# A change to a kernel

A Trainium2 kernel in Tile. Each change is traced through the code before it is run; then its result is given, and at the end why.

## The inputs

The reference program's inputs, by name, type and shape:

~~~text
x: float32 [6250, 256]
src: int32 [100000]
dst: int32 [100000]
edge_weight: float32 [100000]
L0_gnn_W0: float32 [256, 256]
L0_gnn_b0: float32 [256]
L0_gnn_g0: float32 [256]
L0_gnn_beta0: float32 [256]
L0_gnn_W1: float32 [256, 256]
L0_gnn_b1: float32 [256]
L0_gnn_g1: float32 [256]
L0_gnn_beta1: float32 [256]
L0_ffn_Wr: float32 [256, 8]
L0_ffn_br: float32 [8]
L0_ffn_ln_g: float32 [8, 256]
L0_ffn_ln_b: float32 [8, 256]
L0_ffn_W1: float32 [8, 256, 1024]
L0_ffn_b1: float32 [8, 1024]
L0_ffn_W2: float32 [8, 1024, 256]
L0_ffn_b2: float32 [8, 256]
L1_gnn_W_self: float32 [256, 256]
L1_gnn_b_self: float32 [256]
L1_gnn_W_msg: float32 [256, 256]
L1_gnn_b_msg: float32 [256]
L1_gnn_ln_gamma: float32 [256]
L1_gnn_ln_beta: float32 [256]
L1_ffn_attention_mask: float32 [8, 1, 1, 512]
L1_ffn_wr: float32 [256, 1]
L1_ffn_br: float32 [1]
L1_ffn_w1: float32 [256, 1024]
L1_ffn_b1: float32 [1024]
L1_ffn_w2: float32 [1024, 256]
L1_ffn_b2: float32 [256]
~~~

## The kernel

This version passes the check below. Parts that the changes do not touch are left out, as marked.

~~~python
from contextlib import ExitStack
import concourse.bass as bass
import concourse.tile as tile
from concourse import mybir
F32 = mybir.dt.float32
F16 = mybir.dt.float16
I32 = mybir.dt.int32
AF = mybir.ActivationFunctionType
OP = mybir.AluOpType
AX = mybir.AxisListType
PSUM = bass.MemoryType.PSUM
N = 6250
D = 256
E = 100000
P = 128
# ... lines 16 to 30 left out
TB = 256
# ... lines 32 to 50 left out
class K:
    def __init__(self, ctx, tc, A):
        self.ctx, self.tc, self.nc, self.A = ctx, tc, tc.nc, A
    def pool(self, name, bufs=1, psum=False):
        if psum:
            return self.tc.tile_pool(name=name, bufs=bufs, space=PSUM)
        return self.tc.tile_pool(name=name, bufs=bufs)
# ... lines 58 to 93 left out
    def norm0(self):
# ... lines 95 to 97 left out
        G = JG
        for g in range(NB // G):
            xb = self.wk.tile([P, G, D], F32, name="xb", bufs=2)
# ... lines 101 to 110 left out
            xf = self.wk.tile([P, G, D], F32, name="xf", bufs=2)
# ... lines 112 to 126 left out
        nc.vector.tensor_scalar(edge, self.jblk, float(P), None, op0=OP.mult)
# ... lines 128 to 248 left out
    def p4_pools(self, ctx):
        self.pa = ctx.enter_context(self.pool("pa", 2, True))
        self.p4 = ctx.enter_context(self.pool("p4", 1, True))
        self.px = ctx.enter_context(self.pool("px4", 1, True))
        self.pf = ctx.enter_context(self.pool("pf", 2, True))
        self.py = ctx.enter_context(self.pool("py", 1, True))
        self.wr = ctx.enter_context(self.pool("wr", 1))
        self.w4 = ctx.enter_context(self.pool("w4", 1))
    def build(self, i, g):
# ... lines 258 to 261 left out
        at = self.wa.tile([P, JG, SB], F16, name="at")
        for t in range(JG):
            if t % 2 == 0:
                p = self.pt.tile([P, 2, SB], F32, name="pa")
            s = self.wa.tile([P, SB], F16, name="sm", bufs=SMB)
# ... lines 267 to 299 left out
    def linear(self, uT, W, brow):
        nc = self.nc
        ph = self.px.tile([P, D], F32, name="ph")
        nc.tensor.matmul(ph, self.ones, brow, start=True, stop=False)
        for k in range(2):
            for a, b in ((0, 0), (0, 1), (1, 0)):
                nc.tensor.matmul(ph, uT[:, a, k, :], W[:, k, b, :], start=False, stop=(k == 1 and a == 1))
        return ph
    def stats(self, ph, eps):
# ... lines 309 to 311 left out
        nc.vector.bn_stats(st, ph)
# ... lines 313 to 353 left out
    def layer_b(self):
        nc = self.nc
        ats = {}
        def load(m):
            if m < NI * NJG:
                i, g = divmod(m, NJG)
                at = self.wa.tile([P, JG, SB], F16, name="at2", bufs=5)
# ... lines 361 to 377 left out
    def post_a(self, blk, acc):
# ... lines 379 to 395 left out
        ph = self.linear(uT, self.W0, self.b0)
        yield
        t, mv = self.stats(ph, EPS * (SX * SW) ** 2)
# ... lines 399 to 403 left out
        nc.vector.tensor_scalar(hn, ph, mv[:, 0:1], rs, op0=OP.subtract, op1=OP.mult)
# ... lines 405 to 415 left out
    def post_b(self, blk, acc):
# ... lines 417 to 432 left out
        ph = self.linear(uT, self.W1, self.b1)
        yield
        t, mv = self.stats(ph, EPS * (SX * SW) ** 2)
# ... lines 436 to 440 left out
        nc.vector.tensor_scalar(hn, ph, mv[:, 0:1], rs, op0=OP.subtract, op1=OP.mult)
# ... lines 442 to 450 left out
        nc.sync.dma_start(self.X1F[rows, :], x1)
# ... lines 452 to 483 left out
        rf = wp.tile([P, ROW // 2], F32, name="row", bufs=3)
# ... lines 485 to 513 left out
        pi = wp.tile([P, 2], I32, name="pi", bufs=3)
# ... lines 515 to 526 left out
    def expert_bias(self, pool, ps):
        nc, A = self.nc, self.A
        lb = pool.tile([P, NE, 2], F32, name="elb", bufs=1)
        nc.sync.dma_start(lb, A["elb"])
        b1 = pool.tile([P, NE, 8], F32, name="eb1", bufs=1)
        nc.sync.dma_start(b1, A["eb1"])
        bo = pool.tile([P, NE, 8], F32, name="ebo", bufs=1)
# ... lines 534 to 536 left out
        for e in range(NE):
            f = pool.tile([P, 2, HID], F32, name="ebw", bufs=2)
            nc.sync.dma_start(f, A["ew1"][e].rearrange("(k p) h -> p k h", p=P))
            pb = ps.tile([P, 8], F32, name="pb", bufs=1)
# ... lines 541 to 617 left out
    def experts(self):
        nc, tc = self.nc, self.tc
        W, XR, XT, HH, IDX, WT = {}, {}, {}, {}, {}, {}
        def load(b):
# ... lines 622 to 625 left out
            XR[b] = self.wx.tile([P, 2, ROW // 2], F32, name="xrw", bufs=4)
            nc.sync.dma_start(XR[b], self.PERM[bass.ds(r, TB), :].rearrange("(m p) c -> p m c", p=P))
            for n, (o, m) in enumerate(((0, WC1), (WC1, WCOL))):
                w = self.wx.tile([P, (m - o) // 2], F32, name=f"wt{n}", bufs=3)
                W[b, n] = w.bitcast(F16)
                nc.sync.dma_start(w, self.WPK[bass.ds(e, 1), :, o // 2:m // 2].rearrange("e p c -> p (e c)"))
        def turn(b):
# ... lines 633 to 642 left out
            XT[b] = self.wx.tile([P, 2, 2, TB], F16, name="xT", bufs=2)
# ... lines 644 to 650 left out
            WT[b] = self.wx.tile([P, 2], F32, name="wtok", bufs=3)
# ... lines 652 to 656 left out
            IDX[b] = self.wx.tile([P, 2], I32, name="ti", bufs=3)
            nc.vector.tensor_scalar(IDX[b], z, -1.0, None, op0=OP.add)
        def hidden(b):
            w = W[b, 0]
            bias = w[:, 4 * HID:WC1].bitcast(F32)
            HH[b] = self.wx.tile([P, 2, 8, TB], F16, name="hh", bufs=2)
            for c in range(0, 8, 2):
                ph = self.ph.tile([P, 2, TB], F32, name="ph")
                hf = self.wx.tile([P, 2, TB], F32, name="hf", bufs=3)
                for d in range(2):
                    n = 0
                    for k in range(2):
                        for a, q in ((0, 0), (0, 1), (1, 0)):
                            o = (k * 2 + q) * HID + (c + d) * P
                            nc.tensor.matmul(ph[:, d, :], w[:, o:o + P], XT[b][:, a, k, :], start=(n == 0), stop=(n == 5))
                            n += 1
                for d in range(2):
                    nc.scalar.activation(hf[:, d, :], ph[:, d, :], AF.Gelu, bias=bias[:, c + d:c + d + 1],
# ... lines 675 to 677 left out
        def out(b):
            w, hh = W[b, 1], HH[b]
            for m in range(2):
                py = self.py.tile([P, D], F32, name="py")
# ... lines 682 to 687 left out
                y = self.wx.tile([P, D], F32, name="yo", bufs=4)
                nc.vector.tensor_scalar(y, py, WT[b][:, m:m + 1], 1.0 / SW, op0=OP.mult, op1=OP.mult)
                nc.gpsimd.indirect_dma_start(
                    out=self.X1F, out_offset=bass.IndirectOffsetOnAxis(ap=IDX[b][:, m:m + 1], axis=0),
# ... lines 692 to 751 left out
    def norm2(self):
        nc = self.nc
        self.wk = self.w2
        for g in range(NB // JG):
            rows = slice(g * JG * P, (g + 1) * JG * P)
            xb = self.w2.tile([P, JG, D], F32, name="xb2", bufs=3)
            nc.sync.dma_start(xb, self.X1F[rows, :].rearrange("(c p) f -> p c f", p=P))
# ... lines 759 to 761 left out
                nc.vector.bn_stats(st[:, c, :], xb[:, c, :])
                nc.vector.bn_aggr(mv[:, c, :], st[:, c, :])
            rs = self.w2.tile([P, JG], F32, name="rs2")
            self.rsqrt(rs, mv[:, :, 1], JG, EPS, SX)
            nm = self.w2.tile([P, JG], F32, name="nm2")
            nc.vector.scalar_tensor_tensor(nm, mv[:, :, 0], -1.0, rs, op0=OP.mult, op1=OP.mult)
            xf = self.w2.tile([P, JG, D], F32, name="xf2", bufs=2)
            for c in range(JG):
                nc.scalar.activation(xf[:, c, :], xb[:, c, :], AF.Identity, bias=nm[:, c:c + 1], scale=rs[:, c:c + 1])
            nc.scalar.dma_start(self.XN2[rows, :].rearrange("(c p) f -> p c f", p=P), xf)
    @staticmethod
    def chunk_range(j):
        import math
        per = E * P / N
        def slack(m):
            t = min(max(m * P / N, 0.0), 1.0)
            return 4.2 * math.sqrt(E * t * (1 - t)) + 32
        lo = max(0, math.floor((per * j - slack(j)) / P))
        hi = min(C2, math.ceil((per * (j + 1) + slack(j + 1)) / P))
        return lo, hi
    def flag2(self, pool, ps):
        nc = self.nc
        rng = [self.chunk_range(j) for j in range(NB)]
        lo = pool.tile([P, C2], F32, name="clo")
        hi = pool.tile([P, C2], F32, name="chi")
        runs = []
        for c in range(C2):
            js = [j for j in range(NB) if rng[j][0] <= c < rng[j][1]]
            v = (js[0] * P, (js[-1] + 1) * P)
            assert js == list(range(js[0], js[-1] + 1))
            if runs and runs[-1][2] == v:
                runs[-1][1] = c + 1
            else:
                runs.append([c, c + 1, v])
        for a, b, v in runs:
            nc.gpsimd.memset(lo[:, a:b], float(v[0]))
            nc.gpsimd.memset(hi[:, a:b], float(v[1]))
        pad = pool.tile([P, C2], F32, name="cpad")
        nc.vector.tensor_scalar(pad, self.dstf, float(FAR), None, op0=OP.is_equal)
        nc.vector.tensor_tensor(lo, self.dstf, lo, op=OP.is_ge)
        nc.vector.tensor_tensor(hi, self.dstf, hi, op=OP.is_lt)
        nc.vector.tensor_mul(lo, lo, hi)
        nc.vector.tensor_add(lo, lo, pad)
        c = pool.tile([P, 1], F32, name="fc2")
        nc.vector.tensor_reduce(c, lo, op=OP.add, axis=AX.X)
        ch = pool.tile([P, 1], F16, name="fh2")
        nc.vector.tensor_copy(ch, c)
        pf = ps.tile([P, 1], F32, name="pc")
        nc.tensor.matmul(pf, self.ones, ch, start=True, stop=True)
        self.fl2 = self.cp.tile([P, 1], I32, name="fl2")
        nc.vector.tensor_scalar(self.fl2, pf, float(C2 * P), None, op0=OP.is_equal)
    def rsq(self, out, v, n):
        nc = self.nc
        i = self.w4.tile([P, n], I32, name=f"rqi{n}")
        nc.vector.tensor_scalar(i, v.bitcast(I32), 1, None, op0=OP.arith_shift_right)
        yield 1
        nc.vector.tensor_scalar(i, i, -1.0, float(0x5F3759DF), op0=OP.mult, op1=OP.add)
        nc.vector.tensor_scalar(v, v, -0.5, None, op0=OP.mult)
        yield 1
        y = i.bitcast(F32)
        s = self.w4.tile([P, n], F32, name=f"rqs{n}")
        for _ in range(3):
            nc.vector.tensor_mul(s, y, y)
            yield 1
            nc.vector.tensor_mul(s, s, v)
            yield 1
            nc.vector.scalar_tensor_tensor(out, s, 1.5, y, op0=OP.add, op1=OP.mult)
            yield 1
            y = out
    def acquire(self, name):
        while name in self.locks:
            yield 1
        self.locks.add(name)
    def at(self, todo, n, gen):
        todo.setdefault(n, []).append(gen)
    def tick(self, todo, n):
        for gen in todo.pop(n, []):
            d = next(gen, None)
            if d:
                self.at(todo, n + d, gen)
    GS = [4] * 11 + [3, 2]
    def part4(self, agg=None):
        nc = self.nc
        self.locks = set()
        blocks = []
        for g, n in enumerate(self.GS):
            G = {"g": g, "n": n, "done": 0, "b0": sum(self.GS[:g])}
            blocks += [(G, q) for q in range(n)]
        if agg is not None:
            for j, (G, q) in enumerate(blocks):
                if q == 0:
                    gen = self.group(G)
                    next(gen)
                u = self.w4.tile([P, D], F32, name="u4", bufs=2)
                nc.sync.dma_start(u, agg[j * P:(j + 1) * P, 0:D])
                nc.vector.tensor_scalar(u, u, SU, None, op0=OP.mult)
                for _ in self.post2(G, q, u):
                    pass
                if q == G["n"] - 1:
                    for _ in gen:
                        pass
            for _ in self.select(self.w4, lambda: self.pa.tile([P, D], F32, name="pa4")[:, 0:64], lambda: True):
                pass
            return
        rng = [self.chunk_range(j) for j in range(NB)]
        raw, ring, todo = {}, {}, {}
        nxt = [0, 0]
        def gathers(upto):
            while nxt[0] < min(upto, C2):
                c = nxt[0]
                raw[c] = self.wr.tile([P, D], F32, name="raw", bufs=RAW)
                nc.gpsimd.indirect_dma_start(out=raw[c], out_offset=None, in_=self.XN2,
                                             in_offset=bass.IndirectOffsetOnAxis(ap=self.srci[:, c:c + 1], axis=0))
                nxt[0] += 1
        def weighted(upto):
            while nxt[1] < min(upto, C2):
                c = nxt[1]
                gathers(c + RAW)
                t, w, f = self.wr.tile([P, 2, D], F16, name="rows", bufs=RING), self.w8[:, c:c + 1], raw.pop(c)
                nc.scalar.activation(t[:, 0, :], f, AF.Copy, scale=w)
                nc.vector.scalar_tensor_tensor(t[:, 1, :], f, w, t[:, 0, :], op0=OP.mult, op1=OP.subtract)
                ring[c] = t
                nxt[1] += 1
        hot = {}
        def onehots():
            for j in range(NB):
                lo, hi = rng[j]
                dr = self.w4.tile([P, 32], F16, name="dr", bufs=3)
                nc.vector.tensor_scalar(dr[:, 0:hi - lo], self.dstf[:, lo:hi], float(-P * j), None, op0=OP.add)
                for c0 in range(lo, hi, OT):
                    T = min(OT, hi - c0)
                    d = self.w4.tile([P, P, OT], F16, name="d4", bufs=HOTS + 2)
                    nc.vector.tensor_tensor(d[:, :, 0:T], bc(dr[:, None, c0 - lo:c0 - lo + T], [P, P, T]),
                                            self.iotaO[:, :, 0:T], op=OP.is_equal)
                    hot[j, c0] = d
                    yield
        hots = onehots()
        for _ in range(HOTS):
            next(hots)
        n = 0
        weighted(rng[0][1])
        for j, (G, q) in enumerate(blocks):
            if q == 0:
                gen = self.group(G)
                next(gen)
            lo, hi = rng[j]
            nhi = rng[j + 1][1] if j + 1 < NB else C2
            pa = self.pa.tile([P, D], F32, name="pa4")
            end = n + hi - lo
            self.at(todo, n, self.post2(G, q, pa, hi - lo + 2))
            if q == G["n"] - 1:
                self.at(todo, end + 12, gen)
            for c in range(lo, hi):
                if (c - lo) % OT == 0:
                    next(hots, None)
                    d = hot.pop((j, c))
                weighted(hi + -(-(nhi - hi) * (c - lo + 1) // (hi - lo)))
                for a in range(2):
                    nc.tensor.matmul(pa, d[:, :, (c - lo) % OT], ring[c][:, a, :], start=(c == lo and a == 0),
                                     stop=(c == hi - 1 and a == 1))
                self.tick(todo, n)
                n += 1
        self.at(todo, n, self.select(self.w4, lambda: self.pa.tile([P, D], F32, name="pa4")[:, 0:64],
                                     lambda: all(G.get("ws") for G, q in blocks)))
        while todo:
            self.tick(todo, n)
            n += 1
    def post2(self, G, q, agg, wait=1):
        nc, w4 = self.nc, self.w4
        j = G["b0"] + q
        xu = w4.tile([P, 2, D], F32, name="xu4", bufs=3)
        nc.sync.dma_start(xu[:, 0, :], self.XN2[j * P:(j + 1) * P, :])
        yield wait
        nc.scalar.copy(xu[:, 1, :], agg)
        yield 3
        yield from self.acquire("px")
        pT = self.px.tile([P, 4, P], F32, name="pT")
        for k in range(4):
            nc.tensor.transpose(pT[:, k, :], xu[:, k // 2, k % 2 * P:k % 2 * P + P], self.identf)
        yield 3
        xT = w4.tile([P, 4, P], F32, name="xT4", bufs=2)
        nc.scalar.copy(xT, pT)
        self.locks.remove("px")
        yield 4
        if q == 0:
            yield from self.acquire("ph")
        ph = G["ph"][:, q, :]
        nc.tensor.matmul(ph, self.ones, self.b_sm, start=True, stop=False, skip_group_check=True)
        for k in range(4):
            nc.tensor.matmul(ph, xT[:, k, :], self.Wsm[:, k, :], start=False, stop=(k == 3), skip_group_check=True)
        yield 5
        nc.vector.bn_stats(G["st"][:, q, :], ph)
        yield 2
        nc.vector.bn_aggr(G["mv"][:, q, :], G["st"][:, q, :])
        G["done"] += 1
    def group(self, G):
        nc, w4 = self.nc, self.w4
        n, b0 = G["n"], G["b0"]
# ... lines 960 to 973 stand in the diff
        rs = w4.tile([P, 4], F32, name="r4")
        yield from self.rsq(rs[:, 0:n], v[:, 0:n], n)
        nm = w4.tile([P, 4], F32, name="nm4")
        nc.vector.scalar_tensor_tensor(nm[:, 0:n], G["mv"][:, 0:n, 0], -1.0, rs[:, 0:n], op0=OP.mult, op1=OP.mult)
        yield 2
        hn = w4.tile([P, 4, D], F32, name="hn4")
        for q in range(n):
            nc.scalar.activation(hn[:, q, :], G["ph"][:, q, :], AF.Identity, bias=nm[:, q:q + 1], scale=rs[:, q:q + 1])
            yield 1
        self.locks.remove("ph")
        yield 1
        for i in half:
# ... lines 986 to 991 stand in the diff
        st = w4.tile([P, 4, 6], F32, name="st5")
        mv = w4.tile([P, 4, 2], F32, name="mv5")
        for i in half:
            nc.vector.tensor_tensor(x2[:, i], x2[:, i], hn[:, i], op=OP.add)
            yield 2
        for q in range(n):
            nc.vector.bn_stats(st[:, q, :], x2[:, q, :])
            yield 1 + q % 2
        for q in range(n):
            nc.vector.bn_aggr(mv[:, q, :], st[:, q, :])
        yield 1
        s2 = 1.0 / (SX * SX)
        nc.vector.tensor_scalar(v[:, 0:n], mv[:, 0:n, 1], s2, EPS * s2, op0=OP.mult, op1=OP.add)
        yield 1
        rs = w4.tile([P, 4], F32, name="r5")
# ... lines 1007 to 1013 stand in the diff
            nc.scalar.activation(z[:, q, :], x2[:, q, :], AF.Identity, bias=nm[:, q:q + 1], scale=rs[:, q:q + 1])
            yield 1
        zh = w4.tile([P, 4, 2, D], F16, name="zh4", bufs=2)
        nc.scalar.copy(zh[:, 0:n, 0, :], zz)
        yield 2
        for i in half:
            nc.vector.tensor_tensor(zh[:, i, 1, :], z[:, i], zh[:, i, 0, :], op=OP.subtract)
            yield 2
        sc1 = w4.tile([P, D], F32, name="scr4")
        for q in range(n):
            nc.vector.scalar_tensor_tensor(sc1, z[:, q, :], 1.0 / SX, self.wrv, op0=OP.mult, op1=OP.mult,
                                           accum_out=self.ws[:, b0 + q:b0 + q + 1])
            yield 1 + q % 2
        nc.vector.tensor_scalar(self.ws[:, b0:b0 + n], self.ws[:, b0:b0 + n], self.brv[:, 0:1], None, op0=OP.add)
        wy = w4.tile([P, 4], F32, name="wy4", bufs=3)
        nc.vector.tensor_scalar(wy[:, 0:n], self.ws[:, b0:b0 + n], 1.0 / SW, None, op0=OP.mult)
# ... lines 1030 to 1036 stand in the diff
        nc.sync.dma_start(self.BASE[b0 * P:(b0 + n) * P, :].rearrange("(c p) f -> p c f", p=P), h)
        self.locks.remove("chain")
        zT = w4.tile([P, 2, 2, 4 * P], F16, name="zT4")
        yield from self.acquire("ffn")
        for q in range(0, n, 2):
            m = min(2, n - q)
            yield from self.acquire("px")
            pT = self.px.tile([P, 4, P], F32, name="pT").rearrange("p a b -> p (a b)").bitcast(F16)
            pT = pT.rearrange("p (a k c) -> p a k c", a=2, k=2)
            for e in range(m):
                for a in range(2):
                    for k in range(2):
                        nc.tensor.transpose(pT[:, a, k, e * P:(e + 1) * P], zh[:, q + e, a, k * P:(k + 1) * P], self.ident)
            yield 2
            nc.scalar.copy(zT[:, :, :, q * P:(q + m) * P], pT[:, :, :, 0:m * P])
            self.locks.remove("px")
            yield 1
        N4 = n * P
        hh = w4.tile([P, 2, 8, 4 * P], F16, name="hh4")
        for c in range(8):
            pf = self.pf.tile([P, 4 * P], F32, name="pf4")
            m = 0
            for k in range(2):
                for a, b in ((0, 0), (0, 1), (1, 0)):
                    nc.tensor.matmul(pf[:, 0:N4], self.F1[:, k, b, c * P:(c + 1) * P], zT[:, a, k, 0:N4],
                                     start=(m == 0), stop=(m == 5))
                    m += 1
                    if m == 3:
                        yield 2
            hf = w4.tile([P, 4 * P], F32, name="hf4", bufs=2)
            act = dict(bias=self.fb1[:, c:c + 1], scale=1.0 / sc)
            nc.scalar.activation(hf[:, 0:N4], pf[:, 0:N4], AF.Gelu_apprx_tanh, **act)
            nc.scalar.activation(hh[:, 0, c, 0:N4], pf[:, 0:N4], AF.Gelu_apprx_tanh, **act)
            nc.vector.tensor_sub(hh[:, 1, c, 0:N4], hf[:, 0:N4], hh[:, 0, c, 0:N4])
            yield 1
        yield 2
        for q in range(n):
            py = self.py.tile([P, D], F32, name="py4")
            nc.tensor.matmul(py, self.ones, self.fb2, start=True, stop=False)
            for c in range(8):
                for a, b in ((0, 0), (0, 1), (1, 0)):
                    nc.tensor.matmul(py, hh[:, a, c, q * P:(q + 1) * P], self.F2[:, c, b, :], start=False,
                                     stop=(c == 7 and a == 1))
                if c % 2:
                    yield 2
            y = w4.tile([P, D], F32, name="yw4", bufs=2)
            nc.scalar.activation(y, py, AF.Copy, scale=wy[:, q:q + 1])
            nc.sync.dma_start(self.YW[(b0 + q) * P:(b0 + q + 1) * P, :], y)
        self.locks.remove("ffn")
    def select(self, pool, psum, ready):
        nc = self.nc
        big = -3.0e38
        shl = pool.tile([P, 8, 15], I32, name="shl")
        i16 = pool.tile([P, 15], I32, name="si16")
        nc.gpsimd.iota(i16, pattern=[[1, 15]], base=1, channel_multiplier=0)
        for r in range(8):
            nc.vector.tensor_scalar(shl[:, r, :], i16, 28 - 4 * r, None, op0=OP.logical_shift_left)
        def to_float(bits, key, n):
            s = pool.tile([P, n], I32, name=f"sb{n}")
            nc.vector.tensor_scalar(s, key, 31, -1, op0=OP.arith_shift_right, op1=OP.bitwise_xor)
            nc.vector.tensor_scalar(s, s, -2 ** 31, None, op0=OP.bitwise_or)
            nc.vector.tensor_tensor(bits, s, key, op=OP.bitwise_xor)
        th0 = pool.tile([P, 15], I32, name="sth0")
        to_float(th0, shl[:, 0, :], 15)
        one = pool.tile([P, NB], F32, name="sone")
        nc.vector.memset(one, 1.0)
        v = pool.tile([P, 1], F32, name="sv")
        nc.vector.tensor_scalar(v, self.pidx, float(N - (NB - 1) * P), None, op0=OP.is_lt)
        nb = pool.tile([P, 1], F32, name="snb")
        nc.vector.tensor_scalar(nb, v, -big, big, op0=OP.mult, op1=OP.add)
        while not ready():
            yield 1
        w = pool.tile([P, NB], F32, name="sws")
        nc.vector.tensor_copy(w, self.ws)
        last = w[:, NB - 1:NB]
        nc.vector.tensor_scalar(last, last, v, nb, op0=OP.mult, op1=OP.add)
        kb = pool.tile([P, 1], I32, name="skb")
        full = [P, 15, NB]
        for r in range(8):
            sh = 28 - 4 * r
# ... lines 1117 to 1164 left out
    def finish(self, pool, out):
        nc = self.nc
        for g in range(NJG):
            rows = slice(g * JG * P, (g + 1) * JG * P)
            bs = pool.tile([P, JG, D], F32, name="bs", bufs=4)
            nc.scalar.dma_start(bs, self.BASE[rows, :].rearrange("(c p) f -> p c f", p=P))
            yw = pool.tile([P, JG, D], F32, name="yw", bufs=4)
# ... lines 1172 to 1237 left out
def body(tc, A):
    with ExitStack() as ctx:
# ... lines 1240 to 1246 left out
        dt("X1F", [NPAD + 2 * P, D], F32)
# ... lines 1248 to 1255 left out
        with ExitStack() as c1:
# ... lines 1257 to 1268 left out
            with k.pool("tw") as tw:
                k.W0 = k.lin_weights(big, tw, "w0t", SW)
                k.W1 = k.lin_weights(big, tw, "w1t", SW)
                k.b0 = k.row2(big, tw, ["b0"], SX * SW)
# ... lines 1273 to 1282 left out
                nc.sync.dma_start(k.X1F[NPAD:NPAD + 2 * P, :].rearrange("(p c) f -> p (c f)", p=P), z[:, 0:2 * D])
# ... lines 1284 to 1329 left out
        with ExitStack() as c1:
            b4 = k.b4 = c1.enter_context(k.pool("b4"))
            with ExitStack() as c2:
# ... lines 1333 to 1338 left out
                k.ph = c2.enter_context(k.pool("phx", 4, True))
# ... lines 1340 to 1357 left out
def layout(inputs):
# ... lines 1359 to 1374 left out
    for n in ("b0", "g0", "b1", "g1"):
# ... lines 1376 to 1397 left out
def kernel(**inputs):
    import numpy as _np
    import concourse.bacc as _bacc
    from concourse.bass_utils import run_bass_kernel_spmd as _run
# ... lines 1402 to 1412 left out
~~~

## The check

Each version is built for the chip and then run in the instruction-level simulator with its race detector on. The run must end, and the outputs must be finite and agree with the reference within bounds. A version can fail by a data race, a semaphore race, a deadlock, NaN or inf, wrong values, a read of memory that it has not written, or a refusal by the build. The simulator fills memory that was never written with NaN and refuses most reads of bytes that still belong to an earlier tile. Tile gives a tile its slot at its first write; tiles of one tag take their slots in the order in which the code first writes them, while other ready work may be reordered; a deadlock over slots is found when the kernel is built. The race detector takes semaphore waits and drains, with what follows from them, as order. Queue order serves between TensorE's matmuls and transposes, except in the row-tile case below; on another engine it does not order a compute instruction's write after an earlier compute instruction's read, whatever the distance. It also counts as data races, when nothing orders them, two engines on one PSUM bank and 32-partition quadrant, reads included; two matmuls from different row tiles of one tiling mode into one bank and quadrant; and two Pool instructions in which different Q7 cores both read or both write the same 16 partitions, the cores being counted from each operand's start partition. A wait on an engine's compute instruction covers its earlier compute instructions. Most reads of SBUF or PSUM bytes last written under another tensor's name are refused, padding included.

## Change 1, to the kernel above

~~~diff
--- before.py
+++ after.py
@@ -960,14 +960,14 @@
         G["ph"] = self.p4.tile([P, 4, D], F32, name="ph4")
         G["st"] = w4.tile([P, 4, 6], F32, name="st4")
         G["mv"] = w4.tile([P, 4, 2], F32, name="mv4")
-        x2 = w4.tile([P, 4, D], F32, name="x2g", bufs=2)
-        nc.sync.dma_start(x2[:, 0:n, :], self.X1F[b0 * P:(b0 + n) * P, :].rearrange("(c p) f -> p c f", p=P))
         yield
         half = [slice(q, min(q + 2, n)) for q in range(0, n, 2)]
         sc = SX * SW
         while G["done"] < n:
             yield 1
         yield from self.acquire("chain")
+        x2 = w4.tile([P, 4, D], F32, name="x2g")
+        nc.sync.dma_start(x2[:, 0:n, :], self.X1F[b0 * P:(b0 + n) * P, :].rearrange("(c p) f -> p c f", p=P))
         v = w4.tile([P, 4], F32, name="v4")
         nc.vector.tensor_scalar(v[:, 0:n], G["mv"][:, 0:n, 1], EPS * sc * sc, None, op0=OP.add)
         yield 1
@@ -986,6 +986,7 @@
             for w, op in ((self.gam, OP.mult), (self.bet, OP.add)):
                 nc.vector.tensor_tensor(hn[:, i], hn[:, i], bc(w[:, None, :], [P, i.stop - i.start, D]), op=op)
                 yield 2
+        yield 5
         h = hn[:, 0:n, :]
         nc.scalar.activation(h, h, AF.Gelu)
         yield 4
@@ -1007,7 +1008,7 @@
         yield from self.rsq(rs[:, 0:n], v[:, 0:n], n)
         nm = w4.tile([P, 4], F32, name="nm5")
         nc.vector.scalar_tensor_tensor(nm[:, 0:n], mv[:, 0:n, 0], -1.0, rs[:, 0:n], op0=OP.mult, op1=OP.mult)
-        yield 1
+        yield 10
         z = w4.tile([P, 4, D], F32, name="z4")
         zz = z[:, 0:n, :]
         for q in range(n):
@@ -1030,7 +1031,7 @@
         G["ws"] = True
         nc.vector.tensor_scalar(rs[:, 0:n], rs[:, 0:n], 1.0 / SX, 1.0, op0=OP.mult, op1=OP.add)
         nc.vector.tensor_scalar(nm[:, 0:n], nm[:, 0:n], 1.0 / SX, None, op0=OP.mult)
-        yield 1
+        yield 6
         for q in range(n):
             nc.scalar.activation(hn[:, q, :], x2[:, q, :], AF.Identity, bias=nm[:, q:q + 1], scale=rs[:, q:q + 1])
             yield 1
~~~

### Trace

1. The diff, in order.
- Hunk 1: tag `x2g` ([P,4,D] F32, 4096 B per partition) goes from `bufs=2` to one slot. Its tile call and X1F load move from before the first `yield` to after `acquire("chain")`.
- Hunk 2: `yield 5` before the Gelu on `hn`.
- Hunk 3: `yield 1` becomes `yield 10` before `z4`.
- Hunk 4: `yield 1` becomes `yield 6` before the last `hn4` writes.
No semaphore, bank or index is altered.

2. Is `x2` written before its first read? The DMA fills `x2[:, 0:n, :]`; the first read is `tensor_tensor(x2[:, i], x2[:, i], hn[:, i])`, with slices inside 0:n. For n=3, `half` is 0:2 and 2:3. Tile tracks the read after write and puts in the semaphore. The bytes come from X1F rows b0*P to (b0+n)*P, as before.

3. Can one slot for `x2g` stick? Readers and writers of x2 are the adds, bn_stats, the `z` activations and the final `hn` activations, all traced before `self.locks.remove("chain")`. The next group's DMA is traced after it acquires "chain". FFN work uses `zh`, not x2. The release therefore depends on no instruction that needs the new tile.

4. Chain length in ticks for n=4. Before: v 1, rsq 11, nm 2, hn 4, then 1, affine 8, gelu 4, adds 4, stats 6, aggr 1, v 1, rsq 11, then 1, z 4, zh copy 2, sub 4, score 6, then 1, hn 4 = 76. Added: 5+9+5 = 19, giving 95.

5. Group lengths from `chunk_range`: block 0 has 18 chunks, blocks 1 to 3 have 21, 22, 23, so group 0 is 84 ticks. Group 1 is 24+24+24+25 = 97. Middle groups reach 112. Group 10 is 26+25+24+24 = 99, group 11 is 24+23+22 = 69, and group 12 is 21+16 = 37. A group's last block is done at end+19 (2+3+3+4+5+2), so chain runs from about end+20 to end+115. The next group asks 97 or more ticks later through group 10, at end+117 or beyond: chain is free.

6. The tail, with E the end of group 10. Group 11 asks for chain near E+89 and gets it near E+115. It reads `G["mv"]` for nm near E+127, reads ph near E+129 to E+131 and drops "ph" near E+132. Group 12's q=0 asks for "ph" at E+69+21+12 = E+102 and waits. But only `if q == 0` acquires: q=1 traces its matmuls at E+106+12 = E+118, before group 11's reads of its own `ph4`. With 76 ticks, chain would come near E+96 and ph be free near E+113, ahead of E+118. So the added yields really change the trace order here.

7. Does that deadlock on `ph4`, which has one slot? Group 12's first write needs group 11's tile released, hence group 11's `hn` activations. Those need nm and rs from Vector, fed by group 11's finished stats, and the `hn4` slot. That slot depends on group 10's chain work and BASE DMA, traced by about E+115. None needs a TensorE instruction traced after E+118. No cycle runs through the matmul.

8. Does it deadlock on `mv4`, one slot? Group 12's q=1 bn_aggr is traced near E+125, before group 11's nm read near E+127. Its bn_stats needs the held-back matmul, so it is not ready, whereas group 11's rsq and nm operations take no data from group 12. The first writes of ph4 and mv4 still keep group order. `st4` of group 11 was last read by aggregations already traced. The question closes on readiness: no ready operation of group 11 depends on group 12.

9. Does q=1 before q=0 spoil the sums? ph4 columns q=0 and q=1 share one 2 KiB bank. q=1 finishes all five matmuls in one step, then q=0 starts with `start=True`. The Trainium skill's PSUM page says first_mm clears bits and not data, so q=1's finished sum stays, and q=0 overwrites its own columns. TensorE write against the Vector read of that bank is serialised by Tile's bank tracking.

10. Do q=1's other buffers hold? `xT4` has two slots: q=0 keeps one while waiting, q=1 takes the one block 46 used. "px" is dropped by q=0 before it waits for "ph". `done` reaches 2 only after q=0, so group 12 starts its chain with both columns.

11. Do the later phases cope? The FFN of four blocks takes roughly 65 to 70 ticks, under the spacing of chains. `zT4` and `hh4` are first written under "ffn". `zh4` keeps two slots; group g's FFN reads are traced before group g+2 writes. `select` polls `ws`, and `while todo` continues past the last chunk. No lock holder waits on a lock in a ring. SBUF use falls by 4096 B.

12. Weighing. The riskiest new access is group 12's q=1 write of `ph4` and `mv4`, traced ahead of group 11's reads; it closes because those reads stay ready while the writes await their slot. The single `x2g` slot closes on `self.locks.remove("chain")`. The residual risk is a slot deadlock if the build handles that inversion more strictly. The forecast is a pass.

Verdict before the run: it passes the check (chance of passing: 77 in 100).

### Result

The version deadlocked.

~~~text
DeadlockException: Deadlock detected!
Tile ph4_58687 (needed by I-58970, InstMatmult from kernel.py::949) is waiting for a slot of tag 'ph4' (without tag= or offset=, a tile's tag is its name) of pool 'p4' (bufs=1); all of that tag's slots are held by ph4_57908.
If the tiles on a line above must be live at the same time, raise bufs= for their tag or give some of them another tag.
  line 1410, in kernel: with tile.TileContext(nc) as tc:
~~~

## Trying a fix

Step 6 found the inversion: I-58970, line 949's bias matmul, is likely group 12's q=1 writing ph4_58687 before group 11's reads release ph4_57908, the only slot. Steps 7 and 8 wrongly cleared it. Later blocks must wait until their group's q=0 owns "ph"; the new yields can stay.

~~~diff
--- before.py
+++ after.py
@@ -946,4 +946,7 @@
         if q == 0:
             yield from self.acquire("ph")
+            G["own"] = True
+        while not G.get("own"):
+            yield 1
         ph = G["ph"][:, q, :]
         nc.tensor.matmul(ph, self.ones, self.b_sm, start=True, stop=False, skip_group_check=True)
~~~

Group 12's q=1 now traces its matmuls only after group 11 drops "ph", so the reads of `ph4` and `mv4` come first. While q=0 and q=1 wait they hold both `xT4` slots, but group 12 has only two blocks, and "px" is already dropped. Other groups' q=1 comes well after q=0. No tile or byte is added. A different ring behind this one is the remaining risk, and a small one. Chance of passing: 88 in 100.

The patched version passed the check.

The run confirms that the build completes and the outputs hold with all four hunks of the change kept; no hunk was tested alone, and the patched version was not run on a chip. The patch cures the fault for the check. It gives up group 12's early q=1 matmuls. A chain short enough to keep q=1's matmuls behind the release would also do.

## Why change 1 failed

The rule that decides the case: where each engine issues in the order written and the holder's last read waits for work behind a write of the next one-slot tile, every such write has to be traced after that read, and a lock that only one of the writers acquires does not ensure that for the others. It rests on the single slot of `ph4` and on the `tc.manual_schedule()` around `k.part4()`, under which each engine issues its instructions in the order written. The edge that closes the cycle is not printed; that the waiting matmul is group 12's q=1 is inferred from the tick counts, and the patch, which holds back just such matmuls, bears it out.

Before the change the `if q == 0` around the acquire and the single `ph4` slot stood too, and only the shorter chain kept q=1's matmuls behind group 11's reads. By the code's ticks, 76 of them put group 11's release near E+113, ahead of q=1 at E+118; 95 put it near E+132.

On a chip. The build stops while the instructions are being ordered, so no program exists and nothing reaches a chip.

The trace in hindsight. Step 6's counts recompute correctly. Step 7 then said "No cycle runs through the matmul", and step 8 closed "on readiness": it assumed that the builder would always place group 11's rsq, nm and activations ahead of a matmul stalled on the slot. That other ready work may be reordered does not hold inside the `tc.manual_schedule()` around `k.part4()`: by the ticks, group 12's q=1 bn_stats, which needs the stalled matmul, stands ahead of group 11's nm on Vector. Step 12 repeated the assumption.

The printed code showed the warning: a lock whose purpose is to keep the next tile's first write behind the last reads, taken by one q and bypassed by the rest. Step 9's account of the accumulate bits holds, but it treated a broken lock as a question of values. Step 10's remark that group 12 starts its chain with both columns is true of the order in which the code is traced; the build stops afterwards, when it places the instructions.

To carry over. When a change adds `yield` ticks while a lock guards a one-slot tile, recount whether every writer of the next tile, not only the one that acquires, is still traced after the holder's last read. If one is not, do not close the case on the scheduler's freedom to reorder.
